# Two-layer graph transformer with linear attention, graph convolutions and expert layers

A Trainium2 kernel in Tile, and a series of changes to it. Each change is traced through the code, then its result is given.

The kernel runs two layers over 1,250 tokens of 1,024 features, each with an attention mixer, a graph aggregation and a top-2 feed-forward over 8 experts. In the last stage, the token assignments of layer 1 are packed into 12 units of up to four blocks of 128 positions; `taken` holds the count of each unit and `unit_e` its expert. For each unit, indirect DMAs from the GPSIMD queue gather rows into `xq1` (`xe1` for unit 0), VectorE (TensorE for unit 0) transposes them into `xeT1`, TensorE multiplies by `w12` and `w3`, and an accumulating indirect DMA adds the result to `out`. `units_from` works one unit ahead for weights and transposes and two ahead for gathers, and units 5 to 11 stand inside `tc.If(number[u] >= 1)`. Tile derives the semaphores from the accesses to each tile and gives slots at first write: two for `xq1` and `xeT1`, three for "w" and `w3`.

## The inputs

The reference program's inputs, by name, type and shape:

~~~text
x: float32 [1250, 1024]
src: int32 [21250]
dst: int32 [21250]
L0_gnn_W: float32 [1024, 1024]
L0_gnn_b: float32 [1024]
L0_mix_Wq: float32 [1024, 1024]
L0_mix_bq: float32 [1024]
L0_mix_Wk: float32 [1024, 1024]
L0_mix_bk: float32 [1024]
L0_mix_Wv: float32 [1024, 1024]
L0_mix_bv: float32 [1024]
L0_mix_Wo: float32 [1024, 1024]
L0_mix_bo: float32 [1024]
L0_mix_projection: float32 [16, 256, 64]
L0_ffn_router_gate: float32 [1024, 8]
L0_ffn_gate_w: float32 [8, 1024, 512]
L0_ffn_up_w: float32 [8, 1024, 512]
L0_ffn_down_w: float32 [8, 512, 1024]
L1_gnn_W_self0: float32 [1024, 1024]
L1_gnn_W_neigh0: float32 [1024, 1024]
L1_gnn_b0: float32 [1024]
L1_gnn_W_self1: float32 [1024, 1024]
L1_gnn_W_neigh1: float32 [1024, 1024]
L1_gnn_b1: float32 [1024]
L1_mix_Wq: float32 [1024, 1024]
L1_mix_bq: float32 [1024]
L1_mix_Wk: float32 [1024, 1024]
L1_mix_bk: float32 [1024]
L1_mix_Wv: float32 [1024, 1024]
L1_mix_bv: float32 [1024]
L1_mix_Wo: float32 [1024, 1024]
L1_mix_bo: float32 [1024]
L1_mix_P: float32 [16, 64, 64]
L1_ffn_w12: float32 [8, 512, 1024]
L1_ffn_w3: float32 [8, 1024, 256]
L1_ffn_gate_w: float32 [8, 1024]
~~~

## The kernel

This version passes the check below. Parts that the changes do not touch are left out, as marked.

~~~python
from contextlib import ExitStack
from itertools import islice
from types import SimpleNamespace
import concourse.bass as bass
import concourse.tile as tile
from concourse import mybir
from concourse.masks import make_identity
from concourse._compat import with_exitstack
F32 = mybir.dt.float32
F32R = mybir.dt.float32r
F16 = mybir.dt.float16
BF16 = mybir.dt.bfloat16
I32 = mybir.dt.int32
U32 = mybir.dt.uint32
AF = mybir.ActivationFunctionType
OP = mybir.AluOpType
AX = mybir.AxisListType
PSUM = bass.MemoryType.PSUM
DRAM = bass.MemoryType.DRAM
P = 128
N = 1250
D = 1024
KB = D // P
T = 10
TS = [min(P, N - P * t) for t in range(T)]
TOK = [slice(P * t, P * t + TS[t]) for t in range(T)]
CHUNKS = [(0, 418), (418, 416), (834, 416)]
GROUPS = [(0, 4), (4, 8), (8, 10)]
NE = 21250
EC = NE // P
EB = 8
ADJ_D = P * 12210
HEADS = 16
F0 = 256
E = 8
I0 = 512
H1 = 256
CAP = 391
SLOTS = 392
WIDTHS = [248, 296, 344, SLOTS]
B = 32
NI = 13
NG = 4
ROWS = NI * B
WAVES = [(0, 4), (4, 8), (8, 10)]
BLOCKS = 10
UC = 4
NU = 12
COLS = NU * UC
COUNTS = [P * (c + 1) for c in range(UC)]
LN_EPS = 1e-5
EXACT = 4096.0
@with_exitstack
def tile_gps(ctx: ExitStack, tc: tile.TileContext, a: dict, out: bass.AP):
    nc = tc.nc
    const = ctx.enter_context(tc.tile_pool(name="const", bufs=1))
    e = SimpleNamespace(
        wpool=ctx.enter_context(tc.tile_pool(name="weights", bufs=3)),
        small=ctx.enter_context(tc.tile_pool(name="small", bufs=3)),
        psum=ctx.enter_context(tc.tile_pool(name="psum", bufs=8, space=PSUM)))
    dram = ctx.enter_context(tc.tile_pool(name="dram", bufs=1, space=DRAM))
    ctx.enter_context(nc.allow_low_precision(reason="0/1 matrices are exact in bf16, edge counts in float32r"))
    e.ident = const.tile([P, P], F32, name="ident")
    make_identity(nc, e.ident)
    e.eps_t = const.tile([P, 1], F32, name="eps_t")
    nc.vector.memset(e.eps_t, LN_EPS)
    e.iota8 = const.tile([P, T, E], F32, name="iota8")
    nc.gpsimd.iota(e.iota8, pattern=[[0, T], [1, E]], base=0, channel_multiplier=0,
                   allow_small_or_imprecise_dtypes=True)
    e.ones_r = const.tile([P, P], F32R, name="ones_r")
    nc.vector.tensor_scalar(e.ones_r, e.ident, 0.0, 1.0, op0=OP.mult, op1=OP.add)
    e.ones = e.ones_r.bitcast(F32)
    e.dinv = const.tile([P, T], F32, name="dinv")
    e.minv = const.tile([P, T], F32, name="minv")
    e.many = const.tile([1, 1], I32, name="many")
    e.x1n_d = dram.tile([N + 1, D], F32, name="x1n_d")
    e.y_d = dram.tile([E * ROWS + 1, D], F32, name="y_d")
    e.slot_of = const.tile([P, T, 2], I32, name="slot_of")
    e.wts = const.tile([P, T, 2], F32, name="wts")
    e.adj_d = [dram.tile([ADJ_D, 1], F32, name=f"adj{i}_d") for i in range(2)]
    e.key_d = dram.tile([EC + 1, P], F32, name="key_d")
    e.x3n_d = dram.tile([N, D], F32, name="x3n_d")
    e.res_d = [dram.tile([N, D], F32, name=f"res{i}_d") for i in range(4)]
# ... lines 84 to 87 left out
def network(tc: tile.TileContext, a: dict, out: bass.AP, env: SimpleNamespace, exact: bool):
# ... lines 89 to 93 left out
    AGG = F32 if exact else F32R
    turn = [0]
    def evac(dst, src):
        turn[0] += 1
        if turn[0] % 2:
            nc.scalar.copy(dst, src)
        else:
            nc.vector.tensor_copy(dst, src)
    def bank(name):
        return psum.tile([P, 512], F32, name=name, tag="bank")
    def load_w(src, c0, name, rows=D, queue=None):
        w = wpool.tile([P, rows // P, 512], F32, name=name, tag="w")
        (queue or nc.sync).dma_start(w, src[:, c0:c0 + 512].rearrange("(k p) f -> p k f", p=P))
        return w
    def bcast(pool, src, c0, n, name, **kw):
        b = pool.tile([P, n], F32, name=name, **kw)
        nc.sync.dma_start(b, bass.AP(tensor=src.tensor, offset=src.offset + c0, ap=[[0, P], [1, n]]))
        return b
    def layernorm(dst, x, ts, last_on_act=False):
        st = small.tile([P, 2, 6], F32, name="st")
        for j in range(2):
            nc.vector.bn_stats(st[:ts, j, :], x[:, j * 512:(j + 1) * 512])
        mv = small.tile([P, 2], F32, name="mv")
        nc.vector.bn_aggr(mv[:ts], st[:ts].rearrange("p a b -> p (a b)"))
        sd = small.tile([P, 1], F32, name="sd")
        nc.scalar.activation(sd[:ts], mv[:ts, 1:2], AF.Sqrt, bias=eps_t[:ts])
        rs = small.tile([P, 1], F32, name="rs")
        nc.vector.reciprocal(rs[:ts], sd[:ts])
        if last_on_act:
            mm = small.tile([P, 1], F32, name="mm")
# ... lines 124 to 127 left out
    def transpose_rows(dst, src, t, nblk):
        ts = TS[t]
        for b0 in range(0, nblk, 4):
            pt = bank("pt")
            for b in range(4):
                nc.tensor.transpose(pt[:, b * P:b * P + ts], src[:, (b0 + b) * P:(b0 + b + 1) * P], ident[:ts, :ts])
            evac(dst[:, b0:b0 + 4, TOK[t]], pt.rearrange("p (b q) -> p b q", b=4)[:, :, :ts])
    def rows_of(xT, t, w, name, nk=KB, cols=512):
        pr = bank(name)
        for k in range(nk):
            nc.tensor.matmul(pr[:TS[t], :cols], xT[:, k, TOK[t]], w[:, k, :], start=(k == 0), stop=(k == nk - 1))
        return pr
    def parts_of(pool, shape, name):
        return [pool.tile(shape, AGG, name=name + half) for half in (("",) if exact else ("_hi", "_lo"))]
    def split(parts, src, scale=None):
        if scale is None:
            nc.scalar.copy(parts[0], src)
        else:
            nc.scalar.activation(parts[0], src, AF.Copy, scale=scale)
        if not exact:
            if scale is None:
                nc.vector.tensor_sub(parts[1], src, parts[0].bitcast(F32))
            else:
                nc.vector.scalar_tensor_tensor(parts[1], src, scale, parts[0].bitcast(F32), op0=OP.mult,
                                               op1=OP.subtract)
    def residual(pool, i, t, cols, bias):
        xr = pool.tile([P, 512], F32, name="xr", bufs=3)
        nc.sync.dma_start(xr[:TS[t]], (a["x"] if i is None else env.res_d[i])[TOK[t], cols])
        nc.gpsimd.tensor_add(xr[:TS[t]], xr[:TS[t]], bias[:TS[t]])
        return xr
    def by_width(n, widths, work):
        if len(widths) == 1:
            return work(widths[0])
        m = len(widths) // 2
        with tc.If(n <= widths[m - 1]) as cmp:
            by_width(n, widths[:m], work)
        with cmp.Else():
            by_width(n, widths[m:], work)
    s_x0 = ExitStack()
    xT = s_x0.enter_context(tc.tile_pool(name="x0T", bufs=1)).tile([P, KB, N], F32, name="x0T")
    w0 = load_w(a["L0_mix_Wk"], 0, "wk", queue=nc.scalar), load_w(a["L0_mix_Wv"], 0, "wv", queue=nc.scalar)
    def first_rows(lnp, t):
        ts = TS[t]
        xt = lnp.tile([P, D], F32, name="xt")
        nc.sync.dma_start(xt[:ts], a["x"][TOK[t], :])
        xn = lnp.tile([P, D], F32, name="xn")
        layernorm(xn[:ts], xt[:ts], ts)
        transpose_rows(xT, xn[:ts], t, KB)
    def edge_keys(edp, ew, enp):
        ezero = enp.tile([P, 407], F32, name="ezero")
# ... lines 178 to 182 left out
        for j, name in enumerate(("src", "dst")):
            ei = enp.tile([P, EC + 1], I32, name=name + "_i")
# ... lines 185 to 190 left out
            ef = enp.tile([P, EC + 1], F32, name=name + "_f")
            nc.vector.tensor_copy(ef, ei)
            ends.append(ef)
        key = edp.tile([P, EC + 1], F32, name="key")
        nc.vector.scalar_tensor_tensor(key, ends[0], float(N), ends[1], op0=OP.mult, op1=OP.add)
        for c0 in range(0, EC + 1, P):
# ... lines 197 to 199 left out
            kt = ew.tile([P, P], F32, name="keyT")
# ... lines 201 to 203 left out
    def edge_blocks(edp, ew, key):
        spare = edp.tile([P, 1], F32, name="spare")
        nc.gpsimd.iota(spare, pattern=[[0, 1]], base=N * N, channel_multiplier=1, allow_small_or_imprecise_dtypes=True)
        weight = edp.tile([P, P], F32, name="weight")
# ... lines 208 to 210 left out
        cnt = edp.tile([P, EC + 1], F32, name="cnt")
        dup = edp.tile([P, EC + 1], F32, name="dup")
        cell = edp.tile([P, EC + 1], I32, name="cell")
        for b0 in range(0, EC + 1, EB):
            n = min(EB, EC + 1 - b0)
            bs = slice(b0, b0 + n)
            row = ew.tile([P, EB, P], F32, name="keyrow")
            nc.sync.dma_start(row[:, :n, :].rearrange("p c q -> p (c q)"),
                              bass.AP(tensor=key_d.tensor, offset=key_d.offset + b0 * P, ap=[[0, P], [1, n * P]]))
            for c in range(n):
                e = b0 + c
                eq = ew.tile([P, P], BF16, name="eq")
# ... lines 223 to 225 left out
            off = ew.tile([P, EB], F32, name="off")[:, :n]
# ... lines 227 to 235 left out
    def normalized_heads(pool, w, b, dstT, before=lambda t: None):
        ready = None
        for t in range(T):
# ... lines 239 to 243 left out
            q = pool.tile([P, 512], F32, name="q")
            ready = q
            nc.vector.tensor_add(q[:ts], pr[:ts], b[:ts])
            sq = pool.tile([P, 512], F32, name="sq")
            nc.scalar.activation(sq[:ts], q[:ts], AF.Square)
            nr = small.tile([P, 8], F32, name="nr")
# ... lines 250 to 252 left out
            rn = small.tile([P, 8], F32, name="rn")
# ... lines 254 to 258 left out
    with tc.tile_pool(name="edges", bufs=1, side="right") as edp, \
            tc.tile_pool(name="mix0", bufs=1, side="right") as mp, \
            tc.tile_pool(name="mix0w", bufs=2, side="right") as mw:
        projT = mp.tile([P, HEADS // 2, F0], F32, name="projT")
        nc.scalar.dma_start(projT, a["L0_mix_projection"])
        kv = mp.tile([P, HEADS, 2, 65], F32, name="kv")
        with tc.tile_pool(name="mix0k", bufs=1, side="right") as kp, ExitStack() as s_edges:
            blocks = iter(())
            for half in range(2):
# ... lines 268 to 271 left out
                knT = kp.tile([P, 4, N], F32, name="knT")
                v = kp.tile([P, T, 8, 65], F32, name="v")
                nc.gpsimd.memset(v[:, :, :, 64:65], 1.0)
                if half == 0:
                    with tc.tile_pool(name="ln0", bufs=2) as lnp:
# ... lines 277 to 287 left out
                def key_features(pair, j):
# ... lines 289 to 295 left out
                    for hh in range(2):
                        kf = kfs[2 * pair + hh, j] = kp.tile([P, 2, F0], F32, name=f"kf{hh}", bufs=6 + 2 * hh)
# ... lines 298 to 319 left out
                if half == 0 and not exact:
                    ew = s_edges.enter_context(tc.tile_pool(name="edgew", bufs=2))
                    with tc.tile_pool(name="ends", bufs=1) as enp:
                        blocks = edge_blocks(edp, ew, edge_keys(edp, ew, enp))
        attnT = s_at0.enter_context(tc.tile_pool(name="attn0T", bufs=1)).tile([P, KB, N], F32, name="attn0T")
        with tc.tile_pool(name="mix0q", bufs=1, side="right") as qp:
            for half in range(2):
                wq = load_w(a["L0_mix_Wq"], half * 512, "wq")
                bq = bcast(mw, a["L0_mix_bq"], half * 512, 512, "bqk")
                qnT = qp.tile([P, 4, N], F32, name="qnT")
# ... lines 330 to 332 left out
                def features(u):
# ... lines 334 to 336 left out
                    qf = feats[u] = qp.tile([P, 2, 2, 512], F32, name="qf", bufs=2)
# ... lines 338 to 345 left out
                def attend(u):
# ... lines 347 to 350 left out
                    if g == 0:
                        ats[pair] = qp.tile([P, T, P], F32, name="at", bufs=2)
                    at = ats[pair]
                    for hh in range(2):
# ... lines 355 to 360 left out
                        for i0, i1 in ([(0, 4)] if n == 512 else [(0, 1), (1, 2)]):
                            ts = TS[t0 + i0]
                            den = small.tile([P, 4], F32, name="den")
# ... lines 364 to 367 left out
                def turned(pair):
                    at = ats.pop(pair)
                    for t0, t1 in GROUPS:
                        pt = bank("pat")
                        for i, t in enumerate(range(t0, t1)):
                            nc.tensor.transpose(pt[:, i * P:i * P + TS[t]], at[:TS[t], t, :], ident[:TS[t], :TS[t]])
                        n = sum(TS[t0:t1])
                        nc.scalar.copy(attnT[:, half * 4 + pair, t0 * P:t0 * P + n], pt[:, :n])
# ... lines 376 to 386 left out
    adj = s_adj.enter_context(tc.tile_pool(name="adj", bufs=1, side="right")).tile([P, T, N], AGG, name="adj")
    with tc.tile_pool(name="wo0", bufs=1) as bp:
        tables = [d[0:N * N, :].rearrange("(s d) o -> s (d o)", d=N) for d in adj_d]
        most = bp.tile([P, T], F32, name="most")
        nc.vector.memset(most, 0.0)
        for s in range(T):
            for c0 in (0, N // 2):
                cols = slice(c0, c0 + N // 2)
                two = []
                for i in range(2):
                    two.append(bp.tile([P, N // 2], F32, name=f"table{i}", bufs=2))
# ... lines 398 to 409 left out
        if not exact:
            most1 = bp.tile([P, 1], F32, name="most1")
# ... lines 412 to 417 left out
    if not exact:
        with tc.tile_pool(name="deg", bufs=1) as dp:
            degs = dp.tile([2, N], F32, name="degs")
# ... lines 421 to 438 left out
    def loops(op):
        for s in range(T):
            own = adj[:TS[s], s, TOK[s]]
            nc.gpsimd.tensor_tensor(own, own.bitcast(F32), ident[:TS[s], :TS[s]], op=op)
    def aggregate(pa, by_node, parts, to, t0=None):
        for s in range(T):
            for i, part in enumerate(parts):
                edges = adj[:TS[s], s, to]
                feats = part[:TS[s], s, :] if by_node else part[:TS[s], s, t0]
                nc.tensor.matmul(pa, edges if by_node else feats, feats if by_node else edges,
                                 start=(s == 0 and i == 0), stop=(s == T - 1 and i == len(parts) - 1))
    def top2(pool, vals, nt):
        mx = pool.tile([P, nt, E], F32, name="mx")
        ix = pool.tile([P, nt, E], U32, name="ix")
# ... lines 453 to 455 left out
        ixf = pool.tile([P, nt, 2], F32, name="ixf")
        nc.vector.tensor_copy(ixf, ix[:, :, 0:2])
        oh = pool.tile([P, 2, nt, E], F32, name="oh")
# ... lines 459 to 462 left out
    def weigh(pool, oh, w, nt, name):
        g = pool.tile([P, nt, E], F32, name=name)
        g2 = pool.tile([P, nt, E], F32, name=name + "2")
        nc.vector.tensor_mul(g, oh[:, 0], w[:, :, 0:1].to_broadcast([P, nt, E]))
        nc.vector.tensor_mul(g2, oh[:, 1], w[:, :, 1:2].to_broadcast([P, nt, E]))
        nc.vector.tensor_add(g, g, g2)
        return g
    loops(OP.add)
    s_gcn, s_route, s_table = ExitStack(), ExitStack(), ExitStack()
    gp = s_gcn.enter_context(tc.tile_pool(name="gcn", bufs=1, side="right"))
    gw = s_gcn.enter_context(tc.tile_pool(name="gcnw", bufs=2, side="right"))
    def gcn_features(half):
        w = load_w(a["L0_gnn_W"], half * 512, "wgcn")
        b = bcast(gp, a["L0_gnn_b"], half * 512, 512, "bgcn")
        hn = parts_of(gp, [P, T, 512], "hn")
        for t in range(T):
            pr = rows_of(xT, t, w, "ph")
            split([h[:TS[t], t, :] for h in hn], pr[:TS[t]], dinv[:TS[t], t:t + 1])
        return hn, b
    def gcn_rows(t, hn, b, x, spread=False):
        pg = bank("pg")
        aggregate(pg[:TS[t]], True, hn, TOK[t])
        r = gw.tile([P, 512], F32, name="rgcn")
        nc.vector.scalar_tensor_tensor(r[:TS[t]], pg[:TS[t]], dinv[:TS[t], t:t + 1], b[:TS[t]],
                                       op0=OP.mult, op1=OP.add)
        if spread:
            nc.scalar.activation(r[:TS[t]], r[:TS[t]], AF.Relu)
            nc.gpsimd.tensor_add(x, r[:TS[t]], x)
        else:
            nc.vector.scalar_tensor_tensor(x, r[:TS[t]], 0.0, x, op0=OP.max, op1=OP.add)
    hn, b = gcn_features(0)
    for t in range(T):
        xr = gw.tile([P, 512], F32, name="xrg", bufs=3)
# ... lines 496 to 500 left out
    rp = s_route.enter_context(tc.tile_pool(name="route0", bufs=1))
    idx = rp.tile([P, E * NG], I32, name="idx")
    idx_q = rp.tile([P, 4, E * NG], I32, name="idx_q")
    taken = rp.tile([1, E], I32, name="taken")
    with tc.tile_pool(name="route0a", bufs=1) as ra, tc.tile_pool(name="route0w", bufs=2) as rw:
        zero = ra.tile([P, KB], F32, name="zero")
# ... lines 507 to 509 left out
        token = ra.tile([P, T, 2], F32, name="token")
        nc.gpsimd.iota(token, pattern=[[P, T], [0, 2]], base=1, channel_multiplier=1,
                       allow_small_or_imprecise_dtypes=True)
        slots = ra.tile([P, P], F32, name="slots")
        nc.gpsimd.iota(slots, pattern=[[1, P]], base=0, channel_multiplier=0, allow_small_or_imprecise_dtypes=True)
        quarter = ra.tile([P, 1], F32, name="quarter")
        for j in range(4):
            nc.vector.memset(quarter[j * B:(j + 1) * B], float(j))
        before = ra.tile([P, P], BF16, name="before")
# ... lines 519 to 521 left out
        rg = ra.tile([P, KB, E], F32, name="rg")
        nc.sync.dma_start(rg, a["L0_ffn_router_gate"].rearrange("(k p) e -> p k e", p=P))
        lg = ra.tile([P, T, E], F32, name="lg")
        nc.vector.memset(lg, 0.0)
        wts = env.wts
        expert = ra.tile([P, T, 2], F32, name="expert")
        g2 = ra.tile([P, T, 40], F32, name="g2")
        nc.vector.memset(g2, 0.0)
        oh2 = ra.tile([P, 2, T, 40], F32, name="oh2")
        nc.vector.memset(oh2, 0.0)
        gT = ra.tile([40, N], F32R, name="gT")
        ohT = ra.tile([40, 2, N], F32R, name="ohT")
        count = ra.tile([P, T, 2, 6], F32, name="count")
        nc.vector.memset(count, 0.0)
        counted = {}
        power = ra.tile([P, 1], F32, name="power")
        def normalise(t, xt):
            ts = TS[t]
            xn = rw.tile([P, D], F32, name="xn1")
            layernorm(xn[:ts], xt[:ts], ts, last_on_act=t < T - 1)
            if t == T - 1:
                tc.keep_in_program_order(nc.scalar.activation(power, eps_t, AF.Exp))
            nc.sync.dma_start(x1n_d[TOK[t], :], xn[:ts])
            return xn
        def logits(t, xn):
            ts = TS[t]
            xnt = rw.tile([P, KB, P], F32, name="xnt")
# ... lines 549 to 558 left out
        def choose(t0, t1):
            nt, tt = t1 - t0, slice(t0, t1)
            l = lg[:, tt, :]
            m = rw.tile([P, nt], F32, name="m")
# ... lines 563 to 570 left out
            den = rw.tile([P, nt], F32, name="dentop")
# ... lines 572 to 576 left out
            gr = rw.tile([P, nt, E], F32R, name="gr")
# ... lines 578 to 583 left out
        def turn_over(t0, t1):
            n = sum(TS[t0:t1])
            for src, dst in ((g2, gT), (oh2[:, 0], ohT[:, 0]), (oh2[:, 1], ohT[:, 1])):
                pt = bank("ptg")
                for i, t in enumerate(range(t0, t1)):
                    nc.tensor.transpose(pt[:40, i * P:i * P + TS[t]], src[:TS[t], t, :], ident[:TS[t], :TS[t]])
                nc.scalar.copy(dst[:, t0 * P:t0 * P + n], pt[:40, :n])
        def add_count(t, k, row, mask=None, op=None):
            n = row.shape[1]
            c = counted[t, k] = counted.get((t, k), -1) + 1
            junk = rw.tile([P, 512], BF16, name="junk")
            if mask is None:
                nc.vector.tensor_scalar(junk[:TS[t], :n], row, wts[:TS[t], t, k:k + 1], None, op0=op, op1=OP.add,
                                        accum_out=count[:TS[t], t, k, c:c + 1])
            else:
                nc.vector.scalar_tensor_tensor(junk[:TS[t], :n], row, wts[:TS[t], t, k:k + 1], mask, op0=OP.is_equal,
                                               op1=OP.mult, accum_out=count[:TS[t], t, k, c:c + 1])
# ... lines 601 to 614 left out
        def rank(wave):
            t0, t1 = WAVES[wave]
            for k in range(2):
                for t in range(t0):
                    compare(t, k, t0, t1)
                for t in range(t0, t1):
                    for w0, w1 in WAVES[:wave + 1]:
                        compare(t, k, w0, w1)
        ready, chosen = [], []
        for t in range(T + 2):
            if t < T:
                xt = rw.tile([P, D], F32, name="xt1", bufs=3)
# ... lines 627 to 642 left out
        tb = s_table.enter_context(tc.tile_pool(name="table", bufs=1, side="right"))
        spread = tb.tile([P, 4, P], F32, name="spread")
        nc.gpsimd.iota(spread.rearrange("p i (j r) -> p i j r", r=B), pattern=[[-B, 4], [0, 4], [-1, B]], base=0,
                       channel_multiplier=1, allow_small_or_imprecise_dtypes=True)
        above = ra.tile([P, T, 2], F32, name="above")
        nc.vector.tensor_reduce(above, count, AX.X, OP.add)
        keep = ra.tile([P, T, 2], F32, name="keep")
        nc.vector.tensor_scalar(keep, above, CAP - 0.5, None, op0=OP.is_gt)
        grp = ra.tile([P, T, 2], F32, name="grp")
# ... lines 652 to 654 left out
        place = ra.tile([P, T, 2], F32, name="place")
# ... lines 656 to 658 left out
        hit = tb.tile([P, T, 2, E * NG], F32, name="hit")
        nc.vector.tensor_tensor(hit, slots[:, :E * NG].unsqueeze(1).unsqueeze(1).to_broadcast([P, T, 2, E * NG]),
                                grp.unsqueeze(3).to_broadcast([P, T, 2, E * NG]), op=OP.is_equal)
        what = tb.tile([P, T, 2, E * NG], F32R, name="what")
        nc.vector.tensor_mul(what, hit, token.unsqueeze(3).to_broadcast([P, T, 2, E * NG]))
        at = tb.tile([P, T, 2, P], F32R, name="at_slot")
# ... lines 665 to 672 left out
        spread_r = tb.tile([P, 4, P], F32R, name="spread_r")
        nc.vector.tensor_scalar(spread_r, spread, 0.0, None, op0=OP.is_equal)
        row = ra.tile([P, E * NG], F32R, name="row")
        lone = ra.tile([P, E * NG], F32, name="lone")
# ... lines 677 to 679 left out
        full = ra.tile([P, E * NG], F32R, name="full")
# ... lines 681 to 683 left out
        took = ra.tile([1, E], F32, name="took")
# ... lines 685 to 689 left out
        four = ra.tile([P, 4, E * NG], F32, name="four")
# ... lines 691 to 700 left out
    rows1 = s_rows.enter_context(tc.tile_pool(name="rows1", bufs=3, side="right"))
    loops(OP.subtract)
    with s_route:
        quarters = x1n_d.rearrange("n (j f) -> (n j) f", j=4)
        with tc.tile_pool(name="moe0", bufs=1) as mp:
            def first_columns():
                xeT = mp.tile([P, KB, ROWS], F32, name="xeT", bufs=2)
                room = [mp.tile([P, NI, B, KB], F32, name=n).rearrange("p i c b -> p (i c b)") for n in ("xq", "ye")]
# ... lines 709 to 720 left out
            def rows_for(e):
                xq = mp.tile([P, NI, B, KB], F32, name="xq")
                for i in range(NI):
                    g = e * NG + i // 4
                    nc.gpsimd.indirect_dma_start(
                        out=xq[:, i].rearrange("p c b -> p (c b)"), out_offset=None, in_=quarters,
                        in_offset=bass.IndirectOffsetOnAxis(ap=idx_q[:, i % 4, g:g + 1], axis=0))
                return xq
            def columns(xq):
                xeT = mp.tile([P, KB, ROWS], F32, name="xeT", bufs=2)
                for i0 in range(0, NI, 4):
                    i1 = min(i0 + 4, NI)
                    nc.vector.transpose(xeT.rearrange("p b (i r) -> p i b r", r=B)[:, i0:i1],
                                        xq[:, i0:i1].rearrange("p i c b -> p i b c"))
                return xeT
            def weights(e):
                wg, wu = (wpool.tile([P, KB, I0], F32, name=n, tag="w") for n in ("wg", "wu"))
                for w, name in ((wg, "gate"), (wu, "up")):
                    nc.sync.dma_start(w, a[f"L0_ffn_{name}_w"][e].rearrange("(p k) f -> p k f", k=KB))
                wd = mp.tile([P, I0 // P, D], F32, name="wd")
                load = (nc.sync if e else nc.scalar).dma_start(wd, a["L0_ffn_down_w"][e].rearrange("(k p) f -> p k f", p=P))
                if e == 0:
                    tc.keep_in_program_order(load)
                return wg, wu, wd
# ... lines 745 to 747 left out
            for e in range(E):
                wg, wu, wd = ws
                hT = mp.tile([P, I0 // P, SLOTS], F32, name="hT")
                if e + 1 < E:
                    xq = rows_for(e + 1)
                for i in range(I0 // P):
                    ic = slice(i * P, (i + 1) * P)
                    pg, pu = bank("pgate"), bank("pup")
                    sg = mp.tile([P, SLOTS], F32, name="sg", bufs=2)
                    def gate_up(n):
                        for pw, w in ((pg, wg), (pu, wu)):
                            for k in range(KB):
                                nc.tensor.matmul(pw[:, :n], w[:, k, ic], xeT[:, k, :n],
                                                 start=(k == 0), stop=(k == KB - 1))
                        nc.scalar.activation(sg[:, :n], pg[:, :n], AF.Silu)
                        nc.vector.tensor_mul(hT[:, i, :n], sg[:, :n], pu[:, :n])
                    by_width(number[e], WIDTHS, gate_up)
                    if i == 1:
                        wdb = mp.tile([P, I0 // P, KB, P], F32, name="wdb")
# ... lines 767 to 770 left out
                ye = mp.tile([P, NI, B, KB], F32, name="ye")
                for b0 in range(0, KB, 4):
                    pys = [bank("py") for _ in range(4)]
                    def down(n):
                        for b, py in enumerate(pys, b0):
                            for i in range(I0 // P):
                                nc.tensor.matmul(py[:, :n], wdb[:, i, b, :], hT[:, i, :n],
                                                 start=(i == 0), stop=(i == I0 // P - 1))
                            nc.vector.memset(py[:, n:ROWS], 0.0)
                            nc.vector.transpose(ye[:, :, :, b], py[:, :ROWS].rearrange("p (i r) -> p i r", r=B))
# ... lines 781 to 787 left out
    root = small.tile([P, 1], F32, name="root")
    tc.keep_in_program_order(nc.scalar.activation(root, eps_t, AF.Sqrt))
    s_moe = ExitStack()
    mp1 = s_moe.enter_context(tc.tile_pool(name="route1", bufs=1))
    gw = mp1.tile([P, KB, E], F32, name="gw")
    nc.sync.dma_start(gw, a["L1_ffn_gate_w"].rearrange("(k p) e -> p k e", p=P))
    sc = mp1.tile([P, T, E], F32, name="sc")
    nc.vector.memset(sc, 0.0)
    s_pick = ExitStack()
    pk = s_pick.enter_context(tc.tile_pool(name="pick1", bufs=1))
    oh = pk.tile([P, 2, T, E], F32, name="oh1")
    wts = pk.tile([P, 2, T], F32, name="wts1")
    both = pk.tile([P, T, E], BF16, name="both")
    so_far = pk.tile([P, T, E], BF16, name="so_far")
    nc.vector.memset(so_far[:, 0, :], 0.0)
    s_x1 = ExitStack()
    xT = s_x1.enter_context(tc.tile_pool(name="x1T", bufs=1)).tile([P, KB, N], F32, name="x1T")
    with tc.tile_pool(name="mix1", bufs=1) as mp:
        projT = mp.tile([P, KB, P], F32, name="proj1")
# ... lines 807 to 809 left out
        kv = mp.tile([P, KB, P], F32, name="kv1")
        nc.vector.memset(kv, 0.0)
        bqT = mp.tile([P, KB], F32, name="bqT")
        nc.sync.dma_start(bqT, a["L1_mix_bq"])
        bkT = mp.tile([P, KB], F32, name="bkT")
        nc.sync.dma_start(bkT, a["L1_mix_bk"])
        def heads_T(pool, w, b, half, pair):
            qT = pool.tile([P, N], F32, name="qT")
            for c0, n in CHUNKS:
                pq = bank("pqT")
                for k in range(KB):
                    nc.tensor.matmul(pq[:, :n], w[:, k, pair * P:(pair + 1) * P], xT[:, k, c0:c0 + n],
                                     start=(k == 0), stop=(k == KB - 1))
                nc.scalar.activation(qT[:, c0:c0 + n], pq[:, :n], AF.Identity,
                                     bias=b[:, half * 4 + pair:half * 4 + pair + 1])
            return qT
        with tc.tile_pool(name="mix1k", bufs=1) as kp:
            for half in range(2):
# ... lines 828 to 833 left out
                v = kp.tile([P, T, 512], F32, name="v1")
                s_ln = ExitStack()
                if half == 0:
                    lnp = s_ln.enter_context(tc.tile_pool(name="ln1", bufs=2))
                for t in range(T):
                    if half == 0:
                        ts = TS[t]
                        xt = rows1.tile([P, D], F32, name="xt2")
# ... lines 842 to 845 left out
                        for k in range(2):
                            yt = lnp.tile([P, D], F32, name=f"yt{k}")
# ... lines 848 to 861 left out
                kq = s_k.enter_context(tc.tile_pool(name="mix1h", bufs=2))
                for pair in range(4):
                    hp = half * 4 + pair
                    kT = heads_T(kq, wk, bkT, half, pair)
                    kf = kq.tile([P, T, P], F32, name="kf1")
# ... lines 867 to 884 left out
        with tc.tile_pool(name="attn1T", bufs=1) as ap_:
            attnT = ap_.tile([P, KB, N], F32, name="attn1T")
            with tc.tile_pool(name="mix1q", bufs=2) as qp:
                for half in range(2):
                    wq = load_w(a["L1_mix_Wq"], half * 512, "wq1")
                    for pair in range(4):
                        hp = half * 4 + pair
                        qT = heads_T(qp, wq, bqT, half, pair)
                        qfs = [qp.tile([P, 418], F32, name="qf1", bufs=4) for _ in CHUNKS]
# ... lines 894 to 901 left out
            with tc.tile_pool(name="wo1", bufs=1) as bp:
# ... lines 903 to 912 left out
    h1T = s_sage.enter_context(tc.tile_pool(name="h1T", bufs=1, side="right")).tile([P, KB, N], F32, name="h1T")
    with tc.tile_pool(name="sage0", bufs=1) as sp, tc.tile_pool(name="sage0w", bufs=2) as sw:
        b0T = sp.tile([P, KB], F32, name="b0T")
        nc.sync.dma_start(b0T, a["L1_gnn_b0"])
        mrow = sp.tile([P, N], F32, name="mrow")
        for t0, t1 in GROUPS:
            n = sum(TS[t0:t1])
            pm = bank("pmrow")
            for i, t in enumerate(range(t0, t1)):
                diag = sw.tile([P, P], F32, name="diag")
# ... lines 923 to 927 left out
        for half in range(2):
            wn = load_w(a["L1_gnn_W_neigh0"], half * 512, "wn")
            w = load_w(a["L1_gnn_W_self0"], half * 512, "ws")
            for quarter in range(2):
# ... lines 932 to 936 left out
                for f in range(2):
                    fb = half * 4 + quarter * 2 + f
                    for c0, n in CHUNKS:
# ... lines 940 to 944 left out
                        sm = sw.tile([P, 418], F32, name="sm", bufs=1)
# ... lines 946 to 949 left out
    def logits1(t, xn):
        ts = TS[t]
        xnt = pw.tile([P, KB, P], F32, name="xnt1", bufs=1)
# ... lines 953 to 961 left out
    def choose1(t0, t1):
# ... lines 963 to 965 left out
        pr2 = pw.tile([P, nt, 2], F32, name="pr2")
        nc.vector.tensor_sub(pr2, mx[:, :, 0:2], mx[:, :, 0:1].to_broadcast([P, nt, 2]))
        nc.scalar.activation(pr2, pr2, AF.Exp)
        den = pw.tile([P, nt], F32, name="den1")
# ... lines 970 to 975 left out
    with tc.tile_pool(name="sage1", bufs=1) as sp, tc.tile_pool(name="pick1w", bufs=2) as pw:
        for half in range(2):
# ... lines 978 to 985 left out
            if half:
                rows = wpool.tile([P, 4, D], F32, name="rows", tag="w")
            for t in range(T + 1):
                if t < T:
# ... lines 990 to 1003 left out
                    else:
                        nc.sync.dma_start(out[TOK[t], :], rows[:ts, t % 2, :])
                        layernorm(rows[:ts, 2 + t % 2, :], rows[:ts, t % 2, :], ts)
                        nc.scalar.dma_start(env.x3n_d[TOK[t], :], rows[:ts, 2 + t % 2, :])
                if half and t:
                    logits1(t - 1, rows[:, 2 + (t - 1) % 2, :])
                    if t == T - 1:
# ... lines 1011 to 1015 left out
    mp2 = s_moe.enter_context(tc.tile_pool(name="units1", bufs=1, side="right"))
    idx = mp2.tile([P, UC], I32, name="idx1")
    idx_q = mp2.tile([P, UC, COLS], I32, name="idx_q1")
    idx_s = mp2.tile([P, COLS], I32, name="idx_s1")
    gate = mp2.tile([P, COLS], F32, name="gate1")
    unit_e = mp2.tile([1, NU], I32, name="unit_e")
    taken = mp2.tile([1, NU], I32, name="taken1")
    with tc.tile_pool(name="cells", bufs=1) as cp:
        order = cp.tile([P, P], BF16, name="order")
        nc.vector.memset(order, 1.0)
        nc.gpsimd.affine_select(out=order, in_=order, compare_op=OP.is_gt, fill=0.0, base=0, pattern=[[1, P]],
                                channel_multiplier=-1)
        ones_b = cp.tile([P, P], BF16, name="ones_b")
        nc.vector.memset(ones_b, 1.0)
        token1 = cp.tile([P, T], F32, name="token_1")
        nc.gpsimd.iota(token1, pattern=[[P, T]], base=1, channel_multiplier=1, allow_small_or_imprecise_dtypes=True)
        count = cp.tile([P, P], F32, name="count1")
        nc.gpsimd.iota(count, pattern=[[1, P]], base=0, channel_multiplier=0, allow_small_or_imprecise_dtypes=True)
        spread = cp.tile([P, 4, P], F32, name="spread1")
        nc.gpsimd.iota(spread.rearrange("p i (j r) -> p i j r", r=B), pattern=[[-B, 4], [0, 4], [-1, B]], base=0,
                       channel_multiplier=1, allow_small_or_imprecise_dtypes=True)
        spread_r = cp.tile([P, 4, P], F32R, name="spread1_r")
        nc.vector.tensor_scalar(spread_r, spread, 0.0, None, op0=OP.is_equal)
        quarter = cp.tile([P, 1], F32, name="quarter1")
        for j in range(4):
            nc.vector.memset(quarter[j * B:(j + 1) * B], float(j))
        steps = cp.tile([P, BLOCKS], F32, name="steps")
        nc.vector.tensor_scalar(steps, count[:, :BLOCKS], float(P), 0.5, op0=OP.mult, op1=OP.add)
        full = cp.tile([P, BLOCKS - 1], F32, name="full1")
        nc.vector.tensor_scalar(full, count[:, :BLOCKS - 1], float(P), P - 0.5, op0=OP.mult, op1=OP.add)
        run = [cp.tile([P, 16], F32, name=f"run{i}") for i in range(2)]
# ... lines 1047 to 1049 left out
        for t in range(T):
            o = pR[:TS[t], t * E:(t + 1) * E]
            nc.tensor.matmul(o, order[:TS[t], :TS[t]], both[:TS[t], t, :], start=True, stop=(t == 0))
            if t:
                nc.tensor.matmul(o, ones_b[:, :TS[t]], so_far[:, t, :], start=False, stop=True)
# ... lines 1055 to 1057 left out
        ahead = cp.tile([P, T, E], F32, name="ahead")
# ... lines 1059 to 1061 left out
        pick = cp.tile([P, 2, T, E], F32, name="pick")
        nc.vector.tensor_mul(pick, oh, ahead.unsqueeze(1).to_broadcast([P, 2, T, E]))
        rank = cp.tile([P, 2, T], F32, name="rank")
        nc.vector.tensor_reduce(rank, pick, AX.X, OP.add)
        over = cp.tile([P, 2, T, BLOCKS - 1], F32, name="over")
        nc.vector.tensor_tensor(over, rank.unsqueeze(3).to_broadcast([P, 2, T, BLOCKS - 1]),
                                full.unsqueeze(1).unsqueeze(1).to_broadcast([P, 2, T, BLOCKS - 1]), op=OP.is_gt)
        block = cp.tile([P, 2, T], F32, name="block")
        nc.vector.tensor_reduce(block, over, AX.X, OP.add)
        pos = cp.tile([P, 2, T], F32, name="pos")
        nc.vector.scalar_tensor_tensor(pos, block, -float(P), rank, op0=OP.mult, op1=OP.add)
        blocks = cp.tile([P, E, BLOCKS], F32, name="blocks")
        nc.vector.tensor_tensor(blocks, pN[:, :E].unsqueeze(2).to_broadcast([P, E, BLOCKS]),
                                steps.unsqueeze(1).to_broadcast([P, E, BLOCKS]), op=OP.is_gt)
        nb = cp.tile([P, E], F32, name="nb")
        nc.vector.tensor_reduce(nb, blocks, AX.X, OP.add)
        more = cp.tile([P, E], F32, name="more")
        nc.vector.tensor_scalar(more, nb, UC + 0.5, None, op0=OP.is_gt)
        units = run[0][:, 8:16]
        nc.vector.scalar_tensor_tensor(units, nb, 0.5, more, op0=OP.is_gt, op1=OP.add)
        nc.vector.scalar_tensor_tensor(units, nb, 2 * UC + 0.5, units, op0=OP.is_gt, op1=OP.add)
        for i, d in enumerate((1, 2, 4)):
            nc.vector.tensor_add(run[1 - i % 2][:, 8:16], run[i % 2][:, 8:16], run[i % 2][:, 8 - d:16 - d])
        of_unit = cp.tile([1, NU, E], F32, name="of_unit")
        nc.vector.tensor_tensor(of_unit, count[0:1, :NU].unsqueeze(2).to_broadcast([1, NU, E]),
                                run[1][0:1, 8:16].unsqueeze(1).to_broadcast([1, NU, E]), op=OP.is_ge)
        its = cp.tile([1, NU], F32, name="its")
        nc.vector.tensor_reduce(its, of_unit, AX.X, OP.add)
        nc.vector.tensor_scalar(unit_e, its, E - 1.0, None, op0=OP.min)
        per = cp.tile([P, 2, E], F32, name="per")
        each = cp.tile([P, E], F32, name="each")
        nc.vector.scalar_tensor_tensor(each, nb, float(UC), more, op0=OP.min, op1=OP.subtract)
        nc.vector.scalar_tensor_tensor(each, nb, UC + 2.5, each, op0=OP.is_gt, op1=OP.add)
        nc.vector.tensor_scalar(per[:, 0, :], each, float(P), None, op0=OP.mult)
        nc.vector.tensor_scalar(per[:, 1, :], run[1][:, 7:15], float(UC), None, op0=OP.mult)
        mine = cp.tile([P, 2, 2, T], F32, name="mine")
        pick2 = cp.tile([P, 2, 2 * T, E], F32, name="pick2")
# ... lines 1099 to 1102 left out
        nth = cp.tile([P, 2, T], F32, name="nth")
        nc.vector.tensor_tensor(nth, rank, room, op=OP.is_ge)
        third = cp.tile([P, 2, T], F32, name="third")
        nc.vector.scalar_tensor_tensor(third, rank, 0.5, room, op0=OP.mult, op1=OP.is_ge)
        nc.vector.tensor_add(nth, nth, third)
        nc.vector.tensor_add(cell, cell, block)
        nc.vector.scalar_tensor_tensor(cell, nth, float(UC), cell, op0=OP.mult, op1=OP.add)
        nc.vector.tensor_mul(nth, nth, room)
        nc.vector.scalar_tensor_tensor(cell, nth, -1.0 / P, cell, op0=OP.mult, op1=OP.add)
        w_hi = cp.tile([P, 2, T], F32R, name="w_hi")
        nc.vector.tensor_copy(w_hi, wts)
        w_lo = cp.tile([P, 2, T], F32, name="w_lo")
        nc.vector.tensor_sub(w_lo, wts, w_hi.bitcast(F32))
        at = cp.tile([P, 2, T, P], F32R, name="at_pos")
        hit = cp.tile([P, 2, T, COLS], F32, name="hit_cell")
        what = cp.tile([P, 2, T, 3, COLS], F32R, name="what1")
        pt = bank("ptab1")
        for t0 in range(0, T, 2):
# ... lines 1121 to 1129 left out
            for t in range(t0, t0 + 2):
                for k in range(2):
                    nc.tensor.matmul(pt[:, :3 * COLS], at[:TS[t], k, t, :],
                                     what[:TS[t], k, t].rearrange("p a g -> p (a g)"),
                                     start=(t == 0 and k == 0), stop=(t == T - 1 and k == 1))
        row = cp.tile([P, COLS], F32R, name="row1")
        nc.vector.tensor_scalar(row, pt[:, :COLS], -1.0, 0.0, op0=OP.add, op1=OP.max)
        nc.vector.tensor_copy(idx, row[:, :UC].bitcast(F32))
        used = cp.tile([P, COLS], F32R, name="used")
        nc.vector.tensor_scalar(used, pt[:, :COLS], 0.5, None, op0=OP.is_gt)
        pf = bank("pused")
        nc.tensor.matmul(pf[:, :COLS], env.ones_r, used, start=True, stop=True)
        took = cp.tile([1, NU], F32, name="took1")
        nc.vector.tensor_reduce(took, pf[0:1, :COLS].rearrange("p (u c) -> p u c", c=UC), AX.X, OP.add)
        nc.vector.tensor_copy(taken, took)
        ps = bank("pspread1")
        for i in range(4):
            nc.tensor.matmul(ps[:, i * COLS:(i + 1) * COLS], spread_r[:, i, :], row, start=True, stop=True)
        four = cp.tile([P, UC, COLS], F32, name="four1")
        nc.vector.tensor_scalar(four.rearrange("p i g -> p (i g)"), ps[:, :UC * COLS], 4.0, quarter, op0=OP.mult,
                                op1=OP.add)
        nc.vector.tensor_copy(idx_q, four)
        none = cp.tile([P, COLS], F32, name="none")
# ... lines 1153 to 1159 left out
    with tc.tile_pool(name="moe1", bufs=2) as ep:
        SP, ACT = mybir.EngineType.SP, mybir.EngineType.Activation
        def load_unit(w, which, queue):
            for part, name, order in ((w[0], "w12", "e (p k) f -> p (e k) f"), (w[1], "w3", "e (k p) f -> p (e k) f")):
                tc.keep_in_program_order(queue.dma_start(
                    part, a["L1_ffn_" + name][bass.ds(which, 1)].rearrange(order, p=P)))
        def places():
            return (wpool.tile([P, KB, 2 * H1], F32, name="w12", tag="w"),
                    ep.tile([P, H1 // P, D], F32, name="w3", bufs=3))
        def expert_of(u, engine):
            return nc.values_load(unit_e[0:1, u:u + 1], engines=(engine,), min_val=0, max_val=E - 1)
        ws = places()
        load_unit(ws, expert_of(0, SP), nc.sync)
        xe = ep.tile([P, UC, D], F32, name="xe1", bufs=1)
        for c in range(UC):
            whole = nc.gpsimd.indirect_dma_start(
                out=xe[:, c], out_offset=None, in_=env.x3n_d,
                in_offset=bass.IndirectOffsetOnAxis(ap=idx[:, c:c + 1], axis=0))
        with tc.issue_after(whole.ins):
            number = [nc.values_load(taken[0:1, u:u + 1], min_val=0, max_val=UC * P) for u in range(NU)]
        queues = [(nc.sync, SP) if u > 2 else (nc.scalar, ACT) for u in range(NU)]
        which = [None] + [expert_of(u, queues[u][1]) for u in range(1, NU)]
        def when(u, work):
            if u < 5:
                return work()
            with tc.If(number[u] >= 1):
                work()
        xeT = ep.tile([P, KB, UC * P], F32, name="xeT1")
        for c in range(UC):
            for b0 in (0, 4):
                pt = bank("pte1")
                for b in range(4):
                    nc.tensor.transpose(pt[:, b * P:(b + 1) * P], xe[:, c, b0 + b::KB], ident)
                evac(xeT[:, b0:b0 + 4, c * P:(c + 1) * P], pt.rearrange("p (b q) -> p b q", b=4))
        def fetch(u):
            xq = ep.tile([P, UC * 4, B, KB], F32, name="xq1")
            def work(n):
                for i in range(n // B):
                    nc.gpsimd.indirect_dma_start(
                        out=xq[:, i].rearrange("p c b -> p (c b)"), out_offset=None, in_=quarters3,
                        in_offset=bass.IndirectOffsetOnAxis(
                            ap=idx_q[:, i % 4, u * UC + i // 4:u * UC + i // 4 + 1], axis=0))
            when(u, lambda: by_width(number[u], COUNTS, work))
            return xq
        def units_from(u, xeT, ws, coming):
            later = u + 1 < NU
            if u + 2 < NU:
                coming.append(fetch(u + 2))
            if later:
                xq = coming.pop(0)
                xeT2 = ep.tile([P, KB, UC * P], F32, name="xeT1")
                ws2 = places()
            w12, w3 = ws
            hT = ep.tile([P, H1 // P, UC * P], F32, name="h3T")
            def turn(n):
                for c in range(n // P):
                    i0, i1 = 4 * c, 4 * c + 4
                    nc.vector.transpose(xeT2.rearrange("p b (i r) -> p i b r", r=B)[:, i0:i1],
                                        xq[:, i0:i1].rearrange("p i c b -> p i b c"))
            def unit():
                if later:
                    when(u + 1, lambda: load_unit(ws2, which[u + 1], queues[u + 1][0]))
                for i in range(H1 // P):
                    def gate_up(n):
                        p1, p2 = bank("p1"), bank("p2")
                        for pw_, off in ((p1, 0), (p2, H1)):
                            for k in range(KB):
                                nc.tensor.matmul(pw_[:, :n], w12[:, k, off + i * P:off + (i + 1) * P], xeT[:, k, :n],
                                                 start=(k == 0), stop=(k == KB - 1))
                        sg = ep.tile([P, UC * P], F32, name="sg1")
                        nc.scalar.activation(sg[:, :n], p1[:, :n], AF.Silu)
                        nc.vector.tensor_mul(hT[:, i, :n], sg[:, :n], p2[:, :n])
                    by_width(number[u], COUNTS, gate_up)
                if later:
                    when(u + 1, lambda: by_width(number[u + 1], COUNTS, turn))
                def down(n):
                    sent = []
                    for c in range(n // P):
                        ye = ep.tile([P, D], F32, name="ye1", bufs=6)
                        own = gate[:, u * UC + c:u * UC + c + 1]
                        for half in range(2):
                            py = bank("py1")
                            for i in range(H1 // P):
                                nc.tensor.matmul(py, hT[:, i, c * P:(c + 1) * P], w3[:, i, half * 512:(half + 1) * 512],
                                                 start=(i == 0), stop=(i == H1 // P - 1))
                            if half:
                                nc.scalar.activation(ye[:, 512:], py, AF.Copy, scale=own)
                            else:
                                nc.vector.tensor_scalar(ye[:, :512], py, own, None, op0=OP.mult)
                        add = nc.gpsimd.indirect_dma_start(
                            out=out, out_offset=bass.IndirectOffsetOnAxis(
                                ap=idx_s[:, u * UC + c:u * UC + c + 1], axis=0),
                            in_=ye, in_offset=None, bounds_check=N - 1, oob_is_err=False, compute_op=OP.add)
                        for other in sent:
                            tc.declare_no_dep(add.ins, other.ins, reason="no token is twice at an expert")
                        sent.append(add)
                by_width(number[u], COUNTS, down)
                if later and u == NU - 2:
                    units_from(u + 1, xeT2, ws2, coming)
            when(u, unit)
            if later and not (u == NU - 2):
                units_from(u + 1, xeT2, ws2, coming)
        units_from(0, xeT, ws, [fetch(1)])
    s_moe.close()
def _columns(v):
    return v.reshape(KB, P).T
def _pairs(w):
    h, f, d = w.shape
    return w.reshape(h // 2, 2, f, d).transpose(1, 3, 0, 2).reshape(2 * d, h // 2, f)
_LAYOUT = {
# ... lines 1270 to 1282 left out
def kernel(**inputs):
# ... lines 1284 to 1290 left out
    for name, v in inputs.items():
# ... lines 1292 to 1294 left out
        args[name] = nc.dram_tensor(f"in_{name}_dram", v.shape, _mybir.dt.from_np(v.dtype), kind="ExternalInput").ap()
    out = nc.dram_tensor("out_0_dram", (N, D), _mybir.dt.float32, kind="ExternalOutput").ap()
    with _tile.TileContext(nc) as tc:
        tile_gps(tc, args, out)
    r = _run(nc, [arrays], core_ids=[0])
    return r.results[0]["out_0_dram"]
~~~

## The check

Each version is built for the chip and then run in the instruction-level simulator with its race detector on. The run must end, and the outputs must be finite and agree with the reference within bounds. A version can fail by a data race (a PSUM bank conflict among them), a semaphore race, a deadlock, NaN or inf, wrong values, a read of memory that it has not written, or a refusal by the build. The simulator fills memory that was never written with NaN and refuses most reads of bytes that still belong to an earlier tile. Tile gives a tile its slot at its first write; tiles of one tag take their slots in the order in which the code first writes them, while other ready work may be reordered; a deadlock over slots is found when the kernel is built.

## Change 1, to the kernel above

~~~diff
--- before.py
+++ after.py
@@ -1160,9 +1160,8 @@
     with tc.tile_pool(name="moe1", bufs=2) as ep:
         SP, ACT = mybir.EngineType.SP, mybir.EngineType.Activation
         def load_unit(w, which, queue):
-            for part, name, order in ((w[0], "w12", "e (p k) f -> p (e k) f"), (w[1], "w3", "e (k p) f -> p (e k) f")):
-                tc.keep_in_program_order(queue.dma_start(
-                    part, a["L1_ffn_" + name][bass.ds(which, 1)].rearrange(order, p=P)))
+            queue.dma_start(w[0], a["L1_ffn_w12"][bass.ds(which, 1)].rearrange("e (p k) f -> p (e k) f", k=KB))
+            queue.dma_start(w[1], a["L1_ffn_w3"][bass.ds(which, 1)].rearrange("e (k p) f -> p (e k) f", p=P))
         def places():
             return (wpool.tile([P, KB, 2 * H1], F32, name="w12", tag="w"),
                     ep.tile([P, H1 // P, D], F32, name="w3", bufs=3))
~~~

The change writes the two weight loads of `load_unit` as separate `dma_start` calls without `tc.keep_in_program_order`, and gives the `w12` rearrange `k=KB` in place of `p=P`. Two things are to be checked: whether the `w12` pattern puts the same rows of `L1_ffn_w12` on each partition, and whether the loads, free to be reordered, obtain the slots of tags "w" and "w3" without a deadlock.

The tile `w12` is `[P, KB, 2 * H1]`, so one expert's slice supplies 1024 rows, and `KB = D // P` is 8. The group `(p k)` splits into 128 by 8 whether `p=P` or `k=KB` is given, because the other factor is inferred. Row 8p + k lands on partition p, block k. `xe[:, c, b0 + b::KB]` puts feature 8q + b on partition q, block b of `xeT`, so weights and activations still meet on the same partition.

Tags "w" and `w3` have three slots each. The pair of unit u is first written in unit u - 1 (that of unit 0 before `units_from`) and last read in unit u, by `gate_up` and `down`. The pair of unit u + 3 is the first that needs those slots, and its `load_unit` stands in unit u + 2, after every read of unit u.

First writes of one tag keep code order, so a load moved by the scheduler cannot take a slot out of turn. The matmuls wait for the DMA through the tile dependency, so the slots come free in a line without a circle.

Verdict: it passes the check.

Result: the version passed the check.

## Change 2, to the kernel above

~~~diff
--- before.py
+++ after.py
@@ -1172,11 +1172,10 @@
         load_unit(ws, expert_of(0, SP), nc.sync)
         xe = ep.tile([P, UC, D], F32, name="xe1", bufs=1)
         for c in range(UC):
-            whole = nc.gpsimd.indirect_dma_start(
+            nc.gpsimd.indirect_dma_start(
                 out=xe[:, c], out_offset=None, in_=env.x3n_d,
                 in_offset=bass.IndirectOffsetOnAxis(ap=idx[:, c:c + 1], axis=0))
-        with tc.issue_after(whole.ins):
-            number = [nc.values_load(taken[0:1, u:u + 1], min_val=0, max_val=UC * P) for u in range(NU)]
+        number = [nc.values_load(taken[0:1, u:u + 1], min_val=0, max_val=UC * P) for u in range(NU)]
         queues = [(nc.sync, SP) if u > 2 else (nc.scalar, ACT) for u in range(NU)]
         which = [None] + [expert_of(u, queues[u][1]) for u in range(1, NU)]
         def when(u, work):
~~~

The change removes `tc.issue_after(whole.ins)`, so the `values_load` calls that fill `number` are no longer queued behind the last gather into `xe`. Two things are to be checked: whether each `values_load` of `taken` still follows the copy that writes `taken`, and whether the four gathers into `xe` complete before the transposes that read them, wherever the scheduler places the loads.

`nc.vector.tensor_copy(taken, took)` writes the `[1, NU]` tile, and each of the 12 calls `nc.values_load(taken[0:1, u:u + 1], ...)` reads one element of it. That is a read after a write on one tile, so the loads on every engine wait for the VectorE copy. `tc.issue_after(whole.ins)` added a scheduling edge only for instructions on the gather's own engine, GPSIMD. A load there can now precede a gather, but not the copy.

The four gathers write `xe[:, c]` for c = 0 to 3, with offsets from `idx[:, c:c + 1]`. They read neither `number` nor `taken`, and they stand outside the `tc.If` of `when`. `nc.tensor.transpose(pt[:, b * P:(b + 1) * P], xe[:, c, b0 + b::KB], ident)` reads those bytes and therefore waits on the completion of the gather.

The Trainium skill's page "DMA: Bandwidth & Descriptors" states that the full semaphore increment means that all data has landed. The wait holds wherever the loads stand in the queue. `whole` was used only in the removed line.

Verdict: it passes the check.

Result: the version passed the check.

## Change 3, on top of change 2

~~~diff
--- before.py
+++ after.py
@@ -1172,9 +1172,9 @@
         load_unit(ws, expert_of(0, SP), nc.sync)
         xe = ep.tile([P, UC, D], F32, name="xe1", bufs=1)
         for c in range(UC):
-            nc.gpsimd.indirect_dma_start(
+            tc.keep_in_program_order(nc.gpsimd.indirect_dma_start(
                 out=xe[:, c], out_offset=None, in_=env.x3n_d,
-                in_offset=bass.IndirectOffsetOnAxis(ap=idx[:, c:c + 1], axis=0))
+                in_offset=bass.IndirectOffsetOnAxis(ap=idx[:, c:c + 1], axis=0)))
         number = [nc.values_load(taken[0:1, u:u + 1], min_val=0, max_val=UC * P) for u in range(NU)]
         queues = [(nc.sync, SP) if u > 2 else (nc.scalar, ACT) for u in range(NU)]
         which = [None] + [expert_of(u, queues[u][1]) for u in range(1, NU)]
@@ -1184,12 +1184,13 @@
             with tc.If(number[u] >= 1):
                 work()
         xeT = ep.tile([P, KB, UC * P], F32, name="xeT1")
-        for c in range(UC):
-            for b0 in (0, 4):
-                pt = bank("pte1")
-                for b in range(4):
-                    nc.tensor.transpose(pt[:, b * P:(b + 1) * P], xe[:, c, b0 + b::KB], ident)
-                evac(xeT[:, b0:b0 + 4, c * P:(c + 1) * P], pt.rearrange("p (b q) -> p b q", b=4))
+        def turn_first(n):
+            for c in range(n // P):
+                for b0 in (0, 4):
+                    pt = bank("pte1")
+                    for b in range(4):
+                        nc.tensor.transpose(pt[:, b * P:(b + 1) * P], xe[:, c, b0 + b::KB], ident)
+                    evac(xeT[:, b0:b0 + 4, c * P:(c + 1) * P], pt.rearrange("p (b q) -> p b q", b=4))
         def fetch(u):
             xq = ep.tile([P, UC * 4, B, KB], F32, name="xq1")
             def work(n):
@@ -1200,6 +1201,7 @@
                             ap=idx_q[:, i % 4, u * UC + i // 4:u * UC + i // 4 + 1], axis=0))
             when(u, lambda: by_width(number[u], COUNTS, work))
             return xq
+        by_width(number[0], COUNTS, turn_first)
         def units_from(u, xeT, ws, coming):
             later = u + 1 < NU
             if u + 2 < NU:
@@ -1253,11 +1255,9 @@
                             tc.declare_no_dep(add.ins, other.ins, reason="no token is twice at an expert")
                         sent.append(add)
                 by_width(number[u], COUNTS, down)
-                if later and u == NU - 2:
+                if later:
                     units_from(u + 1, xeT2, ws2, coming)
             when(u, unit)
-            if later and not (u == NU - 2):
-                units_from(u + 1, xeT2, ws2, coming)
         units_from(0, xeT, ws, [fetch(1)])
     s_moe.close()
 def _columns(v):
~~~

The change keeps the `xe` gathers in program order, runs the first transposes in `turn_first` at a width chosen from `number[0]`, and calls each next `units_from` inside `unit`. Two things are to be checked: whether `turn_first` writes every column of `xeT` that `gate_up` reads, and whether a unit with `number[u]` of zero is followed only by empty units.

`turn_first(n)` covers `range(n // P)` with `b0` 0 and 4, so it writes all 8 blocks of columns 0 to n - 1. Unit 0's `gate_up` gets its n from the same `number[0]` and `COUNTS` and reads `xeT[:, k, :n]`. Every column read is written. An expert with 1 to 4, 5 to 8 or 9 to 10 blocks gets 1, 2 or 3 units, numbered by the running sum in `run[1]`, so empty units come last.

Tag `xq1` has two slots. Units 0 to 4 stand outside the `tc.If` of `when`, so `fetch(6)` and `fetch(7)` run before unit 5's block and hold both. Inside that block `turn` reads unit 6's tile; then the nested `units_from(6)` calls `fetch(8)`, which needs a slot.

An If block is scheduled as one unit, so unit 6's tile, first written outside, is freed only when the block ends. Unit 7's tile is read later, in unit 6, inside the same block. The block cannot end before `fetch(8)` is placed, and `fetch(8)` has no slot until it ends.

Verdict: it deadlocks.

Result: the version deadlocked.

~~~text
DeadlockException: Deadlock detected!
Tile xq1_19537 (needed by I-19538, BassTileConditionalBlock from kernel.py::1184) is waiting for a slot of tag 'xq1' (without tag= or offset=, a tile's tag is its name) of pool 'moe1' (bufs=2); all of that tag's slots are held by xq1_18650, xq1_19093.
If the tiles on a line above must be live at the same time, raise bufs= for their tag or give some of them another tag.
  line 1296, in kernel: with _tile.TileContext(nc) as tc:
~~~

## Change 4, to the kernel above

~~~diff
--- before.py
+++ after.py
@@ -1254,11 +1254,9 @@
                             tc.declare_no_dep(add.ins, other.ins, reason="no token is twice at an expert")
                         sent.append(add)
                 by_width(number[u], COUNTS, down)
-                if later and u == NU - 2:
+                if later:
                     units_from(u + 1, xeT2, ws2, coming)
             when(u, unit)
-            if later and not (u == NU - 2):
-                units_from(u + 1, xeT2, ws2, coming)
         units_from(0, xeT, ws, [fetch(1)])
     s_moe.close()
 def _columns(v):
~~~

The change makes every next call of `units_from` from inside `unit`, where previously only the call made at `u == NU - 2` stood there. Two things are to be checked: whether every unit after one with `number[u]` below 1 is also empty, and whether the tiles of `xq1`, `xeT1`, "w" and "w3" get and release their slots without a deadlock across the nested `tc.If` blocks.

`units` gives an expert one unit for 1 to 4 blocks, two for 5 to 8 and three for 9 or 10. `each` fills them with 3 blocks a unit at 5 or 6 and 4 above that, so every unit given is nonempty. The running sum in `run[1]` numbers the units without gaps. Empty units are therefore a suffix, and skipping them with their predecessor loses nothing.

Tag `xq1` has two slots. `when` runs units 0 to 4 directly, so `fetch(6)` and `fetch(7)` stand before the `tc.If` of unit 5 and hold both slots. Within that block `turn` reads unit 6's tile, and then `units_from(6)` calls `fetch(8)`, a new first write.

The block is scheduled as one unit, so unit 6's tile, written outside it, is released only after it. Unit 7's tile is read by `turn` in unit 6, further inside. The end of the block waits for `fetch(8)`, and `fetch(8)` waits for that end. `xeT1`, "w" and `w3` would run short too, but only deeper in the nest, after `fetch(8)`.

Verdict: it deadlocks.

Result: the version deadlocked.

~~~text
DeadlockException: Deadlock detected!
Tile xq1_19462 (needed by I-19463, BassTileConditionalBlock from kernel.py::1185) is waiting for a slot of tag 'xq1' (without tag= or offset=, a tile's tag is its name) of pool 'moe1' (bufs=2); all of that tag's slots are held by xq1_18575, xq1_19018.
If the tiles on a line above must be live at the same time, raise bufs= for their tag or give some of them another tag.
  line 1295, in kernel: with _tile.TileContext(nc) as tc:
~~~
